# Causal ReLU attention, then windowed and token-routed attention, four batches of 512

A Trainium2 kernel in raw Bass, and a series of changes to it. Each change is traced through the code, then its result is given.

Each engine runs its own program, and semaphores order the engines while `drain` calls separate dependent instructions on one engine. The first stage is causal ReLU attention over 8 heads: the PE writes scores to banks 4 to 6, ACT and DVE turn them into `simA`, and sums accumulate in banks 0 to 3, while ACT and DVE also run routing steps on `RS`, `RU` and `RE`. The second stage is softmax attention in windows of 64 over head pairs. The third stage loops over `g` and `b`; each trip gathers six chunks of selected rows into the slots of `XN` by one-hot matmuls and handles seven windows, with window `w` using chunk `max(w - 1, 0)`. For each window the scores go through `pC`, a transpose into bank 7 and `pTC`, and a matmul with `XN` counted on `cax_out`.

## The inputs

The reference program's inputs, by name, type and shape:

~~~text
L0_attn_x: float32 [4, 512, 128]
L0_attn_Wq: float32 [8, 128, 128]
L0_attn_Wk: float32 [8, 128, 128]
L0_attn_Wv: float32 [8, 128, 128]
L0_ffn_ln_g: float32 [128]
L0_ffn_ln_b: float32 [128]
L0_ffn_w_qkv: float32 [3072, 128]
L0_ffn_w_lo: float32 [128, 1024]
L0_ffn_rt_q: float32 [2, 128]
L0_ffn_rt_kv: float32 [2, 128]
L0_ffn_qnorm_g: float32 [2, 128]
L0_ffn_cnorm_g: float32 [2, 128]
L0_ffn_null_kv: float32 [2, 2, 16, 1, 64]
L0_ffn_w_q: float32 [2, 1024, 128]
L0_ffn_w_kv: float32 [2, 2048, 128]
L0_ffn_w_out: float32 [2, 128, 1024]
~~~

## The kernel

This version passes the check below. Parts that the changes do not touch are left out, as marked.

~~~python
from contextlib import ExitStack
import numpy as np
import concourse.bass as bass
from concourse import mybir
P = 128
B, N, D = 4, 512, 128
BLK = N // P
NB = B * BLK
HA = 8
DH = 64
H = 16
PAIRS = H // 2
W = 64
NW = N // W
WQ = NW - 1
G = 2
NQ, NKV = 32, 128
NITER = 20
CTX = N - W
KV_W0 = 2
KV_ROWS = (WQ - KV_W0) * B * G
Q_ROWS = WQ * B * G
Q_AT = 64
NEG = -1.0e30
TAKEN = -3.0e38
EPS = [max(4.0 * 0.7**i, 0.03) for i in range(NITER + 1)]
LOWEST = -87.33655
SCALE = DH**-0.5
UNITS = 4
F32 = mybir.dt.float32
BF16 = mybir.dt.bfloat16
ALU = mybir.AluOpType
ACT = mybir.ActivationFunctionType
AX = mybir.AxisListType
def kv_row(w, g, b):
    return (w - KV_W0) * G * B + g * B + b
def q_row(w, g, b):
    return w * G * B + g * B + b
def shape_constants():
# ... lines 40 to 70 left out
    c["eps"] = np.tile(np.stack([1.0 / e, e]).astype(f)[None], (P, 1, 1))
    c["iota"] = np.tile(np.arange(1, P + 1, dtype=f), (P, 1))
# ... lines 73 to 76 left out
CONSTS = ["ident", "causal", "cos", "sin", "window", "rmask", "rinvk", "half", "eps", "iota", "own", "fold"]
def build(nc, dram, out):
    ctx = ExitStack()
    with ctx:
        def sb(name, shape, dt=F32):
            return ctx.enter_context(nc.sbuf_tensor(name, shape, dt))
        def sem(name):
            return ctx.enter_context(nc.semaphore(name))
# ... lines 85 to 112 left out
        NK = sb("NK", [P, G, H])
        NV = sb("NV", [H, G, D])
        wscr = sb("wscr", [P, 2, D])
        gscr = sb("gscr", [P, D])
        RS = sb("RS", [P, CTX])
        RU = sb("RU", [P, CTX])
        RE = sb("RE", [P, CTX])
# ... lines 120 to 131 left out
        EARLY = 14080
        early = sb("early", [P, EARLY])
        STAGE = 14720
        stage = sb("stage", [P, STAGE])
        def part(region, at, shape):
            size = int(np.prod(shape))
            names = "abcd"[:len(shape)]
            v = region[:, at:at + size]
            if len(shape) == 1:
                return v, at + size
            spec = f"p ({' '.join(names)}) -> p {' '.join(names)}"
            return v.rearrange(spec, **{n: s for n, s in zip(names, shape)}), at + size
# ... lines 144 to 189 left out
        assert o <= STAGE, o
        o = 0
        U, o = part(early, o, [WQ, H, NQ])
        axC, o = part(early, o, [H, WQ, NQ])
        pC, o = part(early, o, [2, 4, P])
        pTC, o = part(early, o, [2, 4 * P])
        XN, o = part(early, o, [4, D])
        XT, o = part(early, o, [2, P])
        OH, o = part(early, o, [2, 4, P])
        qsel, o = part(early, o, [G, B, 2 * P])
        qrep, o = part(early, o, [WQ, 4, NQ])
        ntmp, o = part(early, o, [WQ, H])
        assert o <= EARLY, o
        o = 0
# ... lines 204 to 221 left out
        ps = ctx.enter_context(nc.psum_tensor("ps", [P, 8, N], F32))
# ... lines 223 to 310 left out
        N_CONST = len(CONSTS) + 7
        def at_least(eng, s, n):
            if not isinstance(n, int) or n > 0:
                eng.wait_ge(s, n)
        def sweep(eng, n, body):
            body(0, True, False)
            with eng.Fori(1, n - 1) as i:
                body(i, False, False)
            body(n - 1, False, True)
        A_STEPS = [[(m, m * P, m * P, (m + 1) * P) for m in range(BLK)],
# ... lines 321 to 325 left out
        def _(sp):
# ... lines 327 to 334 left out
            sp.dma_start(qg[:], dram["qg"]).then_inc(s_const, 16)
            sp.dma_start(cg[:], dram["cg"].partition_broadcast(P)).then_inc(s_const, 16)
            sp.dma_start(rtq[:], dram["rt_q"]).then_inc(s_const, 16)
            sp.dma_start(rtk[:], dram["rt_kv"]).then_inc(s_const, 16)
            sp.dma_start(nkv[:], dram["null"]).then_inc(s_const, 16)
            sp.dma_start(aq[:], dram["Wq"].rearrange("h e d -> e h d")).then_inc(s_wa, 16)
            sp.dma_start(ak[:], dram["Wk"].rearrange("h e d -> e h d")).then_inc(s_wa, 16)
            sp.dma_start(bv, dram["bv"]).then_inc(s_wb, 16)
            sp.dma_start(bo, dram["bo"]).then_inc(s_wb, 16)
            for t, name in ((cq, "cq"), (ck, "ck"), (cv, "cv"), (co, "co")):
                sp.dma_start(t, dram[name]).then_inc(s_wc, 16)
            sp.dma_start(wvT, dram["WvT"]).then_inc(s_wv, 16)
            sp.dma_start(wqk, dram["wqk"]).then_inc(s_wqk, 16)
            ov = out.rearrange("b (k p) d -> p (b k) d", p=P)
            for b in range(B):
# ... lines 350 to 353 left out
        def _(pool):
# ... lines 355 to 372 left out
            pool.drain()
            pool.tensor_copy(identb[:], ident[:]).then_inc(s_rt, 1)
            for i, t in enumerate((nkb, nvb)):
                for hf in range(2):
                    rows = slice(hf * DH, (hf + 1) * DH)
                    pool.drain()
                    for g in range(G):
                        flat = t[rows, g].rearrange("p a b -> p (a b)")
                        last = pool.tensor_copy(flat[:, hf::H + 2], nkv[rows, i, g, :])
            last.then_inc(s_null, 1)
            pool.drain()
            pool.memset(zerob[:], 0.0)
            pool.tensor_copy(windowb[:], windowf[:]).then_inc(s_bf, 1)
            pool.wait_ge(prep_in, J_GA + 2)
            def head(h, first, last):
                if not first:
                    pool.wait_ge(y_out, 4 * h)
                pool.tensor_copy(gscr[:], GA[:, h, :]).then_inc(g_loaded, 1)
            sweep(pool, HA, head)
            pool.wait_ge(pv_done, 1)
            pool.memset(qbd, 0.0).then_inc(qbd_zero, 1)
            pool.memset(loc[:], 0.0).then_inc(loc_zero, 1)
            def add(p, b, ahead):
                u = 4 * p + b + ahead
                k = (b + ahead) % 2
                pool.wait_ge(roped, u + 1)
                at_least(pool, qkT_out, u - 1)
                pool.tensor_tensor(rot[:, k].rearrange("p a b -> p (a b)"),
                                   r1[:, k].rearrange("p a b c -> p (a b c)"),
                                   r2[:, k].rearrange("p a b c -> p (a b c)"), ALU.add).then_inc(rot_in, 1)
            def w2_load(p):
                if not isinstance(p, int) or p > 0:
                    pool.wait_ge(out_out, 4 * p)
                pool.tensor_copy(wscr[:], W2B[:, bass.ts(p, 2), :]).then_inc(w2_loaded, 1)
            add(0, 0, 0)
            add(0, 0, 1)
            def pair(p, first, last):
                for b in range(UNITS):
                    if not (last and b >= 2):
                        add(p, b, 2)
                    if b == 0:
                        w2_load(p)
# ... lines 415 to 417 left out
            for g in range(G):
                pool.wait_ge(qsel_in, B)
                with pool.Fori(0, B) as b:
                    pool.wait_ge(null_out, g * B + b)
                    src = qsel[:, g, bass.ds(b, 1), NQ:].rearrange("p o (w q) -> p (o w) q", q=NQ)
                    for r in range(4):
                        c = pool.tensor_copy(qrep[:, :, r, :], src)
                    c.then_inc(rep_in, 1)
        @block.tensor
        def _(pe):
            def bank(i, n=1):
                return ps[:, i] if n == 1 else ps[:, i:i + n]
            def job(k):
                at_least(pe, prep_in, k - 3)
                return bank(4 + k % 4)
# ... lines 433 to 451 left out
            for w in range(WQ):
                for b in range(B):
                    t = pe.matmul(ps[Q_AT:Q_AT + Q_ROWS, 1, 0:W], RTq[:, w * B + b, :],
                                  xnT[:, b, W * (w + 1):W * (w + 2)],
                                  start=(w == 0 and b == 0), stop=(w == WQ - 1 and b == B - 1))
            t.then_inc(logits, 1)
            pe.wait_ge(s_wa, 32)
            for j in range(2):
                to = job(J_GA + j)
                for k in range(4):
                    t = pe.matmul(to[:, k * D:(k + 1) * D], aq[:, 4 * j + k, :], ak[:, 4 * j + k, :],
                                  start=True, stop=True)
                t.then_inc(prep_out, 1)
            def products(j0, n, lhs, rhs):
                for j in range(n):
                    to = job(j0 + j)
                    for k in range(4):
                        h = 8 * (j // 2) + 2 * k + j % 2
                        rows = slice(DH * (h % 2), DH * (h % 2 + 1))
                        t = pe.matmul(to[:, k * D:(k + 1) * D], lhs[rows, h // 2, :], rhs[rows, h // 2, :],
                                      start=True, stop=True)
                    t.then_inc(prep_out, 1)
            pe.wait_ge(s_wb, 32)
            products(J_W2B, 4, bv, bo)
            pe.wait_ge(s_wc, 64)
            products(J_G2, 8, cq, ck)
            products(J_W2C, 8, cv, co)
            to = job(J_NULL)
            pe.wait_ge(s_null, 1)
            for g in range(G):
                for p in range(PAIRS):
                    pe.matmul(to[:, g * H:(g + 1) * H], cq[:, g * PAIRS + p, :], nkb[:, g, p, :],
                              start=(p == 0), stop=(p == PAIRS - 1))
                for p in range(PAIRS):
                    t = pe.matmul(to[0:H, P * (g + 1):P * (g + 2)], nvb[:, g, p, :], co[:, g * PAIRS + p, :],
                                  start=(p == 0), stop=(p == PAIRS - 1))
            t.then_inc(prep_out, 1)
            for j in range(7):
                to = job(J_XLN + j)
                for k in range(4):
                    b, w = divmod(4 * j + k, 7)
                    t = pe.transpose(to[:, k * P:(k + 1) * P], xlnT[:, b, W * w:W * w + P], ident[:])
                t.then_inc(prep_out, 1)
            pe.wait_ge(prep_in, J_END)
            pe.wait_ge(r_start, 1)
            pe.wait_ge(s_wv, 16)
            pe.wait_ge(s_bf, 1)
            for b in range(B):
                pe.matmul(bank(b), identb[:], zerob[:], start=True, stop=False)
            def a_y(h, b):
                u = 4 * h + b
                pe.wait_ge(g_loaded, h + 1)
                at_least(pe, v_in, u)
                pe.matmul(bank(7), gscr[:], xnT[:, b, :], start=True, stop=True).then_inc(y_out, 1)
            def a_v(h, b):
                u = 4 * h + b
                pe.wait_ge(y_in, u + 1)
                for k in range(BLK):
                    t = pe.matmul(ps[:, 7, k * D:(k + 1) * D], xnT[:, b, k * P:(k + 1) * P],
                                  wvT[:, bass.ds(h, 1), :].rearrange("p o d -> p (o d)"), start=True, stop=True)
                t.then_inc(v_out, 1)
            def a_scores(h, b, s):
                u = 4 * h + b
                if s == 0:
                    pe.wait_ge(y_in, u + 1)
                if s == 0:
                    at_least(pe, diag_in, u)
                else:
                    at_least(pe, relu_in, 2 * u + s - 2)
                for m, at, q0, q1 in A_STEPS[s]:
                    t = pe.matmul(ps[:, 4 + s, at:at + q1 - q0], xnT[:, b, m * P:(m + 1) * P],
                                  yT[:, b % 2, q0:q1], start=True, stop=True)
                t.then_inc(sc_out, 1)
            def a_sums(h, b, s):
                u = 4 * h + b
                if s == 0:
                    pe.wait_ge(v_in, u + 1)
                    pe.wait_ge(diag_in, u + 1)
                else:
                    pe.wait_ge(relu_in, 2 * u + s)
                for m, at, q0, q1 in A_STEPS[s]:
                    t = pe.matmul(ps[:, b, q0:q1], vN[:, b % 2, m, :], simA[:, b % 2, s, at:at + q1 - q0],
                                  start=False, stop=False, skip_group_check=True)
                return t
            a_y(0, 0)
            a_v(0, 0)
            def head(h, first, last):
                for b in range(UNITS):
                    nh, nb = (h, b + 1) if b < UNITS - 1 else (h + 1, 0)
                    more = not (last and b == UNITS - 1)
                    a_scores(h, b, 0)
                    if b > 0:
                        a_sums(h, b - 1, 2)
                    elif not first:
                        a_sums(h - 1, UNITS - 1, 2)
                    if more:
                        a_y(nh, nb)
                    a_scores(h, b, 1)
                    a_sums(h, b, 0)
                    if more:
                        a_v(nh, nb)
                    a_scores(h, b, 2)
                    a_sums(h, b, 1)
            sweep(pe, HA, head)
            a_sums(HA - 1, UNITS - 1, 2)
            for b in range(B):
                t = pe.matmul(bank(b), ident[:], xnT[:, b, :], start=False, stop=True)
            t.then_inc(pv_done, 1)
            pe.wait_ge(sT_in, B)
            pe.wait_ge(s_wqk, 16)
            pe.wait_ge(s_bf, 1)
            def b_project(p, b, ahead):
                u = 4 * p + b + ahead
                at_least(pe, roped, u)
                q, c = (p, b + ahead) if b + ahead < UNITS else (p + 1, b + ahead - UNITS)
                to = ps[:, 0:2].rearrange("p k (a n) -> p (k a) n", a=2)
                for k in range(BLK):
                    t = pe.matmul(to[:, k, :], xlnT[:, c, k * P:(k + 1) * P],
                                  wqk[:, bass.ds(q, 1), :].rearrange("p o n -> p (o n)"), start=True, stop=True)
                t.then_inc(qk_out, 1)
            def b_turn(p, b, ahead):
                u = 4 * p + b + ahead
                k = (b + ahead) % 2
                pe.wait_ge(rot_in, u + 1)
                at_least(pe, pT_in, u - 1)
                for i in range(2):
                    for t4 in range(BLK):
                        t = pe.transpose(ps[:, 2 + i, t4 * P:(t4 + 1) * P], rot[:, k, t4, i * P:(i + 1) * P],
                                         ident[:])
                t.then_inc(qkT_out, 1)
# ... lines 582 to 593 left out
            def b_turn_probs(p, b, ahead_turned):
                u = 4 * p + b
                pe.wait_ge(norm_in, u + 1)
                if ahead_turned:
                    pe.wait_ge(qkT_in, 3 * u + 6)
                for w in range(NW):
                    t = pe.transpose(ps[:, 2 + w // 4, (w % 4) * P:(w % 4 + 1) * P], pB[:, b % 2, w, :], ident[:])
                t.then_inc(pT_out, 1)
            def b_mix(p, b, i):
                u = 4 * p + b
                pe.wait_ge(pT_in, u + 1)
                at_least(pe, ax_in, 2 * u + i)
                for k in range(4):
                    w = 4 * i + k
                    t = pe.matmul(ps[:, 6, k * P:(k + 1) * P], xln[:, b * 7 + max(w - 1, 0), :],
                                  pTB[:, b % 2, w, :], start=True, stop=True)
                t.then_inc(ax_out, 1)
            def b_out(p, b):
                u = 4 * p + b
                pe.wait_ge(w2_loaded, p + 1)
                at_least(pe, loc_in, u)
                pe.wait_ge(ax_in, 2 * u + 2)
                for hf in range(2):
                    t = pe.matmul(ps[:, 7].rearrange("p (w q) -> p w q", q=W), wscr[:, hf, :],
                                  axB[:, b % 2, :, hf * W:(hf + 1) * W], start=(hf == 0), stop=(hf == 1))
                t.then_inc(out_out, 1)
# ... lines 620 to 622 left out
            pe.wait_ge(qbd_zero, 1)
            def pair(p, first, last):
                for b in range(UNITS):
                    before = (p, b - 1) if b > 0 else (None if first else (p - 1, UNITS - 1))
# ... lines 627 to 649 left out
            rows = slice(Q_AT, Q_AT + Q_ROWS)
            pe.transpose(ps[:, 5, 0:Q_ROWS], qhalf[rows, :], ident[rows, rows]).then_inc(code_out, 1)
            for b in range(B):
                pe.wait_ge(ohq_in, b + 1)
# ... lines 654 to 658 left out
            for g in range(G):
                with pe.Fori(0, B) as b:
                    it = b + g * B
                    def gather(k):
                        n = 1 if k == 0 else (k + 3) // 2
                        pe.wait_ge(xn_in, it * 6 + k)
                        if k > 0:
                            pe.wait_ge(oh_in, it * 5 + k)
                        for c in range(n):
                            rows = P if k == 0 else min(P, W * (k + 2) - c * P)
                            onehot = ident[:] if k == 0 else OH[0:rows, k % 2, c, :]
                            t = pe.matmul(ps[:, 4, 0:D], onehot,
                                          xhat[0:rows, bass.ds(b * BLK + c, 1), :].rearrange("p o d -> p (o d)"),
                                          start=(c == 0), stop=(c == n - 1))
                        t.then_inc(gx_out, 1)
                    def turn(k):
                        pe.wait_ge(xn_in, it * 6 + k + 1)
                        pe.wait_ge(xt_in, it * 6 + k)
                        if k == 0:
                            pe.wait_ge(null_in, it + 1)
                        pe.transpose(ps[:, 2, P:2 * P], XN[:, k % 4, :], ident[:]).then_inc(xt_out, 1)
                    def scores(w):
                        k, n = max(w - 1, 0), (W if w == 0 else P)
                        pe.wait_ge(xt_in, it * 6 + k + 1)
                        if w >= 2:
                            pe.wait_ge(cexp_in, it * WQ + w - 1)
                        for hg in range(4):
                            t = pe.matmul(ps[:, 5 + w % 2, hg * P:hg * P + n],
                                          U[:, w, 4 * hg:4 * hg + 4, :].rearrange("p h q -> p (h q)"),
                                          XT[:, k % 2, 0:n], start=True, stop=True)
                        t.then_inc(csim_out, 1)
                    for s in range(8):
                        if s == 0:
                            pe.wait_ge(cax_in, it * WQ)
                        elif s % 2 == 0:
                            pe.wait_ge(u_act, it * 4 + s // 2)
                        elif s > 1:
                            pe.wait_ge(u_dve, it * 4 + s // 2)
                        for i in range(2):
                            t = pe.matmul(ps[:, s % 2, i * WQ * NQ:(i + 1) * WQ * NQ], G2[:, g * H + 2 * s + i, :],
                                          qsel[:, g, bass.ds(b, 1), NQ:].rearrange("p o n -> p (o n)"),
                                          start=True, stop=True)
                        t.then_inc(u_out, 1)
                    pe.wait_ge(rep_in, it + 1)
                    pe.wait_ge(pnT_in, it)
                    for w in range(WQ):
                        t = pe.matmul(ps[:, 2, w * H:(w + 1) * H], qrep[:, w].rearrange("p r q -> p (r q)"),
                                      NK[:, g, :], start=True, stop=True)
                    t.then_inc(null_out, 1)
                    gather(0)
                    turn(0)
                    gather(1)
                    pe.wait_ge(u_act, it * 4 + 4)
                    pe.wait_ge(u_dve, it * 4 + 4)
                    scores(0)
                    for w in range(WQ):
                        if w + 1 < WQ:
                            scores(w + 1)
                        if w + 1 <= 5:
                            turn(w + 1)
                        if w + 2 <= 5:
                            gather(w + 2)
                        n = W if w == 0 else P
                        pe.wait_ge(cnorm_in, it * WQ + w + 1)
                        pe.wait_ge(cpT_in, it * WQ + w)
                        for hg in range(4):
                            t = pe.transpose(ps[:, 7, hg * P:(hg + 1) * P], pC[:, w % 2, hg, :], ident[:])
                        t.then_inc(cpT_out, 1)
                        pe.wait_ge(cpT_in, it * WQ + w + 1)
                        if w >= 2:
                            pe.wait_ge(cax_in, it * WQ + w - 1)
                        pe.matmul(ps[:, w % 2, :], XN[0:n, max(w - 1, 0) % 4, :], pTC[0:n, w % 2, :],
                                  start=True, stop=True).then_inc(cax_out, 1)
                    pe.wait_ge(pn16_in, it + 1)
                    for w in range(WQ):
                        t = pe.matmul(ps[0:H, 2, 256 + w * NQ:256 + (w + 1) * NQ],
                                      pn16[:, 4 * w:4 * w + 4, :].rearrange("p a b -> p (a b)"), fold[:],
                                      start=True, stop=True)
                    t.then_inc(pnT_out, 1)
                    pe.wait_ge(cout_in, it)
                    pe.wait_ge(cax_in, it * WQ + WQ)
                    for h in range(H):
                        pe.matmul(ps[:, 3, 0:WQ * NQ], W2C[:, g * H + h, :],
                                  axC[:, h].rearrange("p w q -> p (w q)"), start=(h == 0), stop=False)
                    pe.wait_ge(pnT_in, it + 1)
                    pe.matmul(ps[:, 3, 0:WQ * NQ], NV[:, g, :], pnT[:], start=False, stop=True).then_inc(cout_out, 1)
            pe.wait_ge(cout_in, G * B)
            for b in range(B):
# ... lines 747 to 766 left out
        def _(act):
# ... lines 768 to 777 left out
            def job(k):
                act.wait_ge(prep_out, k + 1)
                return ps[:, 4 + k % 4, :]
            for b in range(B):
                act.activation(xnT[:, b, :], job(b), ACT.Copy).then_inc(prep_in, 1)
            for b in range(B):
                act.activation(xlnT[:, b, :], job(4 + b), ACT.Identity, bias=lnb[:, 0:1],
                               scale=lng[:, 0:1]).then_inc(prep_in, 1)
            def evacuate(j0, n, to):
                for j in range(n):
                    act.activation(to[:, 4 * j:4 * j + 4, :], job(j0 + j).rearrange("p (a b) -> p a b", b=D),
                                   ACT.Copy).then_inc(prep_in, 1)
            evacuate(J_GA, 2, GA)
            def evacuate_products(j0, n, to):
                for j in range(n):
                    at = 8 * (j // 2) + j % 2
                    act.activation(to[:, at:at + 7:2, :], job(j0 + j).rearrange("p (a b) -> p a b", b=D),
                                   ACT.Copy).then_inc(prep_in, 1)
# ... lines 796 to 803 left out
            act.wait_ge(r_start, 1)
            def descend(i, first=False):
                if not first:
                    act.wait_ge(r_u, i)
                act.activation(RE[:], rmask[:] if first else RU[:], ACT.Exp, scale=eps[:, 0, bass.ds(i, 1)],
                               accum_out=rsum[:])
                act.drain()
                act.activation(rln[:], rsum[:], ACT.Ln, scale=rinvk[:, 0:1]).then_inc(r_l, 1)
            def a_y(h, b):
                act.wait_ge(y_out, 4 * h + b + 1)
                act.activation(yT[:, b % 2, :], ps[:, 7, :], ACT.Copy).then_inc(y_in, 1)
            def a_relu(h, b, s):
                act.wait_ge(sc_out, 3 * (4 * h + b) + s + 1)
                n = (N, 2 * P)[s - 1]
                act.activation(simA[:, b % 2, s, 0:n], ps[:, 4 + s, 0:n], ACT.Relu,
                               scale=1.0 / N).then_inc(relu_in, 1)
            a_y(0, 0)
            def head(h, first, last):
                for b in range(UNITS):
                    if not (last and b == UNITS - 1):
                        a_y(*((h, b + 1) if b < UNITS - 1 else (h + 1, 0)))
                    a_relu(h, b, 1)
                    a_relu(h, b, 2)
                    if first and b in (1, 2):
                        descend(b - 1, first=(b == 1))
                    if not first and not last and b < 3:
                        descend(3 * h - 1 + b)
            sweep(act, HA, head)
            act.wait_ge(pv_done, 1)
            for b in range(B):
                act.activation(sT[:, b, :], ps[:, b, :], ACT.Copy).then_inc(sT_in, 1)
            def b_turned(p, b, ahead):
                u = 4 * p + b + ahead
                act.wait_ge(qkT_out, u + 1)
                at_least(act, sim_out, u)
                q = ps[:, 2, :].rearrange("p (w q) -> p w q", q=W)
                act.activation(kT, ps[:, 3, :], ACT.Copy).then_inc(qkT_in, 1)
                for hf in range(2):
                    rows = slice(DH * hf, DH * (hf + 1))
                    act.activation(qbd[rows, :, W * hf:W * (hf + 1)], q[rows], ACT.Copy,
                                   scale=SCALE).then_inc(qkT_in, 1)
            def b_exp(p, b, i):
                u = 4 * p + b
                if i == 0:
                    act.wait_ge(max_in, u + 1)
                    at_least(act, pT_out, u - 1)
                for w in range(4 * i, 4 * i + 4):
                    t = act.activation(pB[:, b % 2, w, :], ps[:, 4 + w // 4, (w % 4) * P:(w % 4 + 1) * P], ACT.Exp,
                                       bias=nmB[:, b % 2, w:w + 1], accum_out=rsB[:, b % 2, w:w + 1])
                if i == 1:
                    t.then_inc(exp_in, 1)
            def b_mixed(p, b, i):
                u = 4 * p + b
                act.wait_ge(ax_out, 2 * u + i + 1)
                if i == 0:
                    at_least(act, out_out, u - 1)
                act.activation(axB[:, b % 2, 4 * i:4 * i + 4, :],
                               ps[:, 6, :].rearrange("p (w n) -> p w n", n=P), ACT.Copy).then_inc(ax_in, 1)
            act.wait_ge(qbd_zero, 1)
            b_turned(0, 0, 0)
            def pair(p, first, last):
                for b in range(UNITS):
                    before = (p, b - 1) if b > 0 else (None if first else (p - 1, UNITS - 1))
                    b_exp(p, b, 0)
                    if before:
                        b_mixed(*before, 0)
                    b_exp(p, b, 1)
                    if before:
                        b_mixed(*before, 1)
                    if not (last and b == UNITS - 1):
                        b_turned(p, b, 1)
# ... lines 875 to 878 left out
            for g in range(G):
                with act.Fori(0, B) as b:
                    it = b + g * B
                    def turned(k):
                        act.wait_ge(xt_out, it * 6 + k + 1)
                        act.activation(XT[:, k % 2, :], ps[:, 2, P:2 * P], ACT.Copy).then_inc(xt_in, 1)
                    def probs(w):
                        n = W if w == 0 else P
                        act.wait_ge(cmax_in, it * WQ + w + 1)
                        if w >= 2:
                            act.wait_ge(cpT_out, it * WQ + w - 1)
                        for hg in range(4):
                            act.activation(pC[:, w % 2, hg, 0:n], ps[:, 5 + w % 2, hg * P:hg * P + n], ACT.Exp,
                                           bias=nmC[:, w % 2, hg:hg + 1], accum_out=rsC[:, w % 2, hg:hg + 1])
                        act.activation(pnC[:, w % 2, :], dnC[:, w % 2, :], ACT.Exp).then_inc(cexp_in, 1)
                    for s in range(0, 8, 2):
                        act.wait_ge(u_out, it * 8 + s + 1)
                        act.activation(U[:, :, 2 * s:2 * s + 2, :].rearrange("p w h q -> p h w q"),
                                       ps[:, 0, 0:2 * WQ * NQ].rearrange("p (h w q) -> p h w q", h=2, q=NQ),
                                       ACT.Copy, scale=SCALE).then_inc(u_act, 1)
                    turned(0)
                    probs(0)
                    for w in range(WQ):
# ... lines 902 to 906 left out
                        act.activation(axC[:, :, w, :], ps[:, w % 2, :].rearrange("p (h q) -> p h q", q=NQ),
                                       ACT.Copy).then_inc(cax_in, 1)
                    act.wait_ge(pnT_out, it + 1)
                    act.activation(pnT[:], ps[0:H, 2, 256:256 + WQ * NQ], ACT.Copy).then_inc(pnT_in, 1)
            for b in range(B):
                act.wait_ge(ft_out, b + 1)
# ... lines 913 to 922 left out
        def _(dve):
            def rsqrt_step(n0, n1):
                r, v, t = rs3[:, n0:n1], var3[:, n0:n1], tmp3[:, n0:n1]
                dve.tensor_tensor(t, r, r, ALU.mult)
                dve.drain()
                dve.tensor_tensor(t, t, v, ALU.mult)
                dve.drain()
                dve.tensor_scalar(t, t, -0.5, 1.5, ALU.mult, ALU.add)
                dve.drain()
                dve.tensor_tensor(r, r, t, ALU.mult)
                dve.drain()
# ... lines 934 to 953 left out
            dve.tensor_scalar(var3[:, 1, :], tmp3[:, 0, :], 1e-5, None, ALU.add)
            dve.tensor_scalar(var3[:, 2, :], tmp3[:, 0, :], 1e-24 / D, 2.0**40, ALU.max, ALU.mult).then_inc(s_var, 1)
            dve.wait_ge(s_ln, 2)
            rsqrt_step(1, 3)
# ... lines 958 to 977 left out
            def new_bound(i):
                dve.wait_ge(r_l, i + 1)
                dve.tensor_scalar(rna[:], rln[:], eps[:, 1, bass.ds(i, 1)], rm[:, 0:1], ALU.mult, ALU.add)
                dve.drain()
            def descend(i):
                new_bound(i - 1)
                dve.tensor_tensor(rm[:], rsmax[:], rna[:], ALU.min)
                dve.drain()
                dve.tensor_scalar(RU[:], RS[:], rna[:, 0:1], rm[:, 0:1], ALU.min, ALU.subtract).then_inc(r_u, 1)
            def pick(rows, n):
                dve.max(rm8[rows, :], RU[rows, 0:n])
                dve.drain()
                dve.match_replace(RU[rows, 0:n], rm8[rows, :], RU[rows, 0:n], TAKEN)
                dve.drain()
            def a_v(h, b):
                dve.wait_ge(v_out, 4 * h + b + 1)
                dve.tensor_copy(vN[:, b % 2], ps[:, 7, :].rearrange("p (k d) -> p k d", d=D)).then_inc(v_in, 1)
            def a_diag(h, b):
                dve.wait_ge(sc_out, 3 * (4 * h + b) + 1)
                blocks = lambda t: t.rearrange("p (m n) -> p m n", n=P)
                dve.scalar_tensor_tensor(out=blocks(simA[:, b % 2, 0, :]), in0=blocks(ps[:, 4, :]), scalar=0.0,
                                         in1=causal[:].unsqueeze(1).broadcast_to([P, BLK, P]),
                                         op0=ALU.max, op1=ALU.mult).then_inc(diag_in, 1)
            a_v(0, 0)
            def head(h, first, last):
                for b in range(UNITS):
                    a_diag(h, b)
                    if not (last and b == UNITS - 1):
                        a_v(*((h, b + 1) if b < UNITS - 1 else (h + 1, 0)))
                    if first and b == 2:
                        descend(1)
                    if not first and not last and b < 3:
                        descend(3 * h - 1 + b)
                    if last:
                        if b == 0:
                            new_bound(NITER - 1)
                            dve.tensor_scalar(RU[:], RS[:], rna[:, 0:1], 0.0, ALU.subtract, ALU.min)
                            dve.drain()
                            dve.tensor_scalar(RU[:], RU[:], 1.0 / EPS[NITER], LOWEST, ALU.mult, ALU.max)
                            dve.drain()
                        for _ in range(NKV // 8 // UNITS):
                            pick(slice(0, KV_ROWS), CTX)
                        pick(qrows, W)
            sweep(dve, HA, head)
            assert NQ // 8 == UNITS
            dve.tensor_scalar(RS[:], RU[:], TAKEN / 2, None, ALU.is_lt)
            dve.drain()
            dve.memset(RU[:], 1.0)
            dve.drain()
            dve.tensor_tensor_scan(RE[:], RU[:], RS[:], 0.0, ALU.mult, ALU.add)
            dve.drain()
            dve.scalar_tensor_tensor(out=RE[:], in0=RE[:], scalar=half[:, 0:1], in1=RS[:], op0=ALU.add, op1=ALU.mult)
            dve.drain()
# ... lines 1031 to 1034 left out
            def b_rope(p, b, ahead):
                u = 4 * p + b + ahead
                k, c = (b + ahead) % 2, (b + ahead) % UNITS
                dve.wait_ge(qk_out, u + 1)
                at_least(dve, rot_in, u - 1)
                src = ps[:, 0:2].rearrange("p k (a h e) -> p (k a) h e", a=2, e=DH)
                e2 = DH // 2
# ... lines 1042 to 1046 left out
            def b_max(p, b):
                dve.wait_ge(sim_out, 4 * p + b + 1)
                dve.tensor_reduce(nmB[:, b % 2, :], ps[:, 4:6].rearrange("p k (w n) -> p (k w) n", n=P), AX.X,
                                  ALU.max, negate=True).then_inc(max_in, 1)
            def b_norm(p, b):
                dve.wait_ge(exp_in, 4 * p + b + 1)
                dve.reciprocal(riB[:], rsB[:, b % 2, :])
                dve.drain()
                dve.tensor_tensor(pB[:, b % 2], pB[:, b % 2], riB[:].unsqueeze(2).broadcast_to([P, NW, P]),
                                  ALU.mult).then_inc(norm_in, 1)
            def b_probs(p, b):
                u = 4 * p + b
                dve.wait_ge(pT_out, u + 1)
                at_least(dve, ax_out, 2 * u - 2)
                dve.tensor_copy(pTB[:, b % 2], ps[:, 2:4].rearrange("p k (w n) -> p (k w) n", n=P)).then_inc(pT_in, 1)
            def b_add(p, b):
                dve.wait_ge(out_out, 4 * p + b + 1)
                dve.tensor_tensor(loc[:, b, :], loc[:, b, :], ps[:, 7, :], ALU.add).then_inc(loc_in, 1)
            dve.wait_ge(pv_done, 1)
            dve.wait_ge(loc_zero, 1)
            b_rope(0, 0, 0)
            b_rope(0, 0, 1)
            def pair(p, first, last):
                for b in range(UNITS):
                    before = (p, b - 1) if b > 0 else (None if first else (p - 1, UNITS - 1))
                    b_max(p, b)
                    if not (last and b >= 2):
                        b_rope(p, b, 2)
                    b_norm(p, b)
                    if before:
                        b_add(*before)
                    b_probs(p, b)
            sweep(dve, PAIRS, pair)
            b_add(PAIRS - 1, UNITS - 1)
            dve.wait_ge(code_out, 1)
            dve.memset(pC[:, 0], 0.0)
            dve.tensor_copy(kvcode[:, 0:3, :], ps[:, 4, 0:3 * KV_ROWS].rearrange("p (c r) -> p c r", c=3))
            dve.tensor_copy(kvcode[0:W, 3, :], ps[0:W, 4, 3 * KV_ROWS:4 * KV_ROWS])
            dve.tensor_copy(qrow_t[:], ps[:, 5, 0:Q_ROWS])
            dve.drain()
            gb = G * B
            dve.tensor_copy(qcode[:, 0, :], qrow_t[:, 0:gb])
# ... lines 1089 to 1113 left out
            for g in range(G):
                with dve.Fori(0, B) as b:
                    it = b + g * B
                    def onehots(k):
                        dve.wait_ge(gx_out, it * 6 + k - 1)
                        n = (k + 3) // 2
                        for c in range(n):
                            rows = min(P, W * (k + 2) - c * P)
                            col = (k + 1 - KV_W0) * gb + g * B
                            t = dve.tensor_scalar(OH[0:rows, k % 2, c, :], iota[0:rows, :],
                                                  kvcode[0:rows, c, bass.ds(b + col, 1)], None, ALU.is_equal)
                        t.then_inc(oh_in, 1)
                    def gathered(k):
                        dve.wait_ge(gx_out, it * 6 + k + 1)
                        dve.tensor_tensor(XN[:, k % 4, :], ps[:, 4, 0:D], cg[:, g, :], ALU.mult).then_inc(xn_in, 1)
                    def maxima(w):
                        n = W if w == 0 else P
                        dve.wait_ge(csim_out, it * WQ + w + 1)
                        nm = nmC[:, w % 2, :]
                        null = nsC[:, 4 * w:4 * w + 4]
                        dve.tensor_reduce(nm, ps[:, 5 + w % 2, :].rearrange("p (h n) -> p h n", n=P)[:, :, 0:n], AX.X,
                                          ALU.max, negate=True)
                        dve.drain()
                        dve.tensor_tensor(nm, nm, null, ALU.min)
                        dve.drain()
                        dve.tensor_tensor(dnC[:, w % 2, :], nm, null, ALU.subtract).then_inc(cmax_in, 1)
                    def norms(w):
                        n = W if w == 0 else P
                        dve.wait_ge(cexp_in, it * WQ + w + 1)
                        dve.tensor_tensor(riC[:], rsC[:, w % 2, :], pnC[:, w % 2, :], ALU.add)
                        dve.drain()
                        dve.reciprocal(riC[:], riC[:])
                        dve.drain()
                        dve.tensor_tensor(pnall[:, 4 * w:4 * w + 4], pnC[:, w % 2, :], riC[:], ALU.mult)
                        dve.tensor_tensor(pC[:, w % 2, :, 0:n], pC[:, w % 2, :, 0:n],
                                          riC[:].unsqueeze(2).broadcast_to([P, 4, n]), ALU.mult).then_inc(cnorm_in, 1)
                    for s in range(1, 8, 2):
                        dve.wait_ge(u_out, it * 8 + s + 1)
                        dve.tensor_scalar(U[:, :, 2 * s:2 * s + 2, :].rearrange("p w h q -> p h w q"),
                                          ps[:, 1, 0:2 * WQ * NQ].rearrange("p (h w q) -> p h w q", h=2, q=NQ),
                                          SCALE, None, ALU.mult).then_inc(u_dve, 1)
                    dve.wait_ge(null_out, it + 1)
                    dve.tensor_tensor(ntmp, ps[:, 2, 0:WQ * H].rearrange("p (w h) -> p w h", h=H),
                                      own[:].unsqueeze(1).broadcast_to([P, WQ, H]), ALU.mult)
                    dve.drain()
                    dve.tensor_reduce(nsC[:], ntmp.rearrange("p w (a b) -> p (w a) b", b=4), AX.X, ALU.add,
                                      negate=True)
                    dve.drain()
                    dve.tensor_scalar(nsC[:], nsC[:], SCALE, None, ALU.mult).then_inc(null_in, 1)
# ... lines 1163 to 1167 left out
                    for w in range(WQ):
# ... lines 1169 to 1178 left out
                        n = W if w == 0 else P
                        dve.tensor_copy(pTC[0:n, w % 2, :], ps[0:n, 7, :]).then_inc(cpT_in, 1)
                    dve.drain()
                    dve.tensor_tensor(pn16[:], pnall[:].unsqueeze(2).broadcast_to([P, WQ * 4, 4]),
                                      own[:, 0:4].unsqueeze(1).broadcast_to([P, WQ * 4, 4]),
                                      ALU.mult).then_inc(pn16_in, 1)
                    dve.wait_ge(cout_out, it + 1)
                    dve.tensor_copy(oT[:, bass.ds(b, 1), 0, g, NQ:].rearrange("p o s -> p (o s)"), ps[:, 3, 0:NQ])
# ... lines 1187 to 1206 left out
def kernel(L0_attn_x, L0_attn_Wq, L0_attn_Wk, L0_attn_Wv, L0_ffn_ln_g, L0_ffn_ln_b, L0_ffn_w_qkv, L0_ffn_w_lo,
# ... lines 1208 to 1232 left out
    dram = {k[3:]: nc.dram_tensor(k, v.shape, mybir.dt.from_np(v.dtype), kind="ExternalInput").ap()
            for k, v in arrays.items()}
    out = nc.dram_tensor("out", (B, N, D), F32, kind="ExternalOutput").ap()
# ... lines 1236 to 1239 left out
~~~

## The check

Each version is built for the chip and then run in the instruction-level simulator with its race detector on. The run must end, and the outputs must be finite and agree with the reference within bounds. A version can fail by a data race (a PSUM bank conflict among them), a semaphore race, a deadlock, NaN or inf, wrong values, a read of memory that it has not written, or a refusal by the build. The simulator fills memory that was never written with NaN and refuses most reads of bytes that still belong to an earlier tile.

## Change 1, to the kernel above

This one passes the check and is taken as given; a later change starts from it.

~~~diff
--- before.py
+++ after.py
@@ -1079,7 +1079,6 @@
             sweep(dve, PAIRS, pair)
             b_add(PAIRS - 1, UNITS - 1)
             dve.wait_ge(code_out, 1)
-            dve.memset(pC[:, 0], 0.0)
             dve.tensor_copy(kvcode[:, 0:3, :], ps[:, 4, 0:3 * KV_ROWS].rearrange("p (c r) -> p c r", c=3))
             dve.tensor_copy(kvcode[0:W, 3, :], ps[0:W, 4, 3 * KV_ROWS:4 * KV_ROWS])
             dve.tensor_copy(qrow_t[:], ps[:, 5, 0:Q_ROWS])
~~~

## Change 2, to the kernel above

~~~diff
--- before.py
+++ after.py
@@ -466,7 +466,7 @@
                 for j in range(n):
                     to = job(j0 + j)
                     for k in range(4):
-                        h = 8 * (j // 2) + 2 * k + j % 2
+                        h = 4 * j + k
                         rows = slice(DH * (h % 2), DH * (h % 2 + 1))
                         t = pe.matmul(to[:, k * D:(k + 1) * D], lhs[rows, h // 2, :], rhs[rows, h // 2, :],
                                       start=True, stop=True)
@@ -477,7 +477,7 @@
             products(J_G2, 8, cq, ck)
             products(J_W2C, 8, cv, co)
             to = job(J_NULL)
-            pe.wait_ge(s_null, 1)
+            pe.wait_ge(s_null, 16 * 8)
             for g in range(G):
                 for p in range(PAIRS):
                     pe.matmul(to[:, g * H:(g + 1) * H], cq[:, g * PAIRS + p, :], nkb[:, g, p, :],
@@ -492,12 +492,12 @@
                     b, w = divmod(4 * j + k, 7)
                     t = pe.transpose(to[:, k * P:(k + 1) * P], xlnT[:, b, W * w:W * w + P], ident[:])
                 t.then_inc(prep_out, 1)
+            STEPS = [[(0, 0)], [(1, 0), (3, 384)], [(2, 0)]]
             pe.wait_ge(prep_in, J_END)
             pe.wait_ge(r_start, 1)
-            pe.wait_ge(s_wv, 16)
-            pe.wait_ge(s_bf, 1)
-            for b in range(B):
-                pe.matmul(bank(b), identb[:], zerob[:], start=True, stop=False)
+            pe.wait_ge(s_wa, 48)
+            for b in range(B):
+                pe.matmul(bank(b), ident[:], xnT[:, b, :], start=True, stop=False)
             def a_y(h, b):
                 u = 4 * h + b
                 pe.wait_ge(g_loaded, h + 1)
@@ -514,24 +514,23 @@
                 u = 4 * h + b
                 if s == 0:
                     pe.wait_ge(y_in, u + 1)
-                if s == 0:
-                    at_least(pe, diag_in, u)
-                else:
-                    at_least(pe, relu_in, 2 * u + s - 2)
-                for m, at, q0, q1 in A_STEPS[s]:
-                    t = pe.matmul(ps[:, 4 + s, at:at + q1 - q0], xnT[:, b, m * P:(m + 1) * P],
-                                  yT[:, b % 2, q0:q1], start=True, stop=True)
+                at_least(pe, relu_in, 3 * u + s - 2)
+                at_least(pe, diag_in, 3 * u + s - 2)
+                for m, at in STEPS[s]:
+                    n = N - P * m
+                    t = pe.matmul(ps[:, 4 + s, at:at + n], xnT[:, b, m * P:(m + 1) * P],
+                                  yT[:, b % 2, m * P:N], start=True, stop=True)
                 t.then_inc(sc_out, 1)
-            def a_sums(h, b, s):
+            def a_sums(h, b, s, last=False):
                 u = 4 * h + b
                 if s == 0:
                     pe.wait_ge(v_in, u + 1)
-                    pe.wait_ge(diag_in, u + 1)
-                else:
-                    pe.wait_ge(relu_in, 2 * u + s)
-                for m, at, q0, q1 in A_STEPS[s]:
-                    t = pe.matmul(ps[:, b, q0:q1], vN[:, b % 2, m, :], simA[:, b % 2, s, at:at + q1 - q0],
-                                  start=False, stop=False, skip_group_check=True)
+                pe.wait_ge(relu_in, 3 * u + s + 1)
+                pe.wait_ge(diag_in, 3 * u + s + 1)
+                for m, at in STEPS[s]:
+                    n = N - P * m
+                    t = pe.matmul(ps[:, b, m * P:N], vN[:, b % 2, m, :], simA[:, b % 2, s, at:at + n],
+                                  start=False, stop=last, skip_group_check=True)
                 return t
             a_y(0, 0)
             a_v(0, 0)
@@ -541,7 +540,7 @@
                     more = not (last and b == UNITS - 1)
                     a_scores(h, b, 0)
                     if b > 0:
-                        a_sums(h, b - 1, 2)
+                        a_sums(h, b - 1, 2, last)
                     elif not first:
                         a_sums(h - 1, UNITS - 1, 2)
                     if more:
@@ -553,12 +552,9 @@
                     a_scores(h, b, 2)
                     a_sums(h, b, 1)
             sweep(pe, HA, head)
-            a_sums(HA - 1, UNITS - 1, 2)
-            for b in range(B):
-                t = pe.matmul(bank(b), ident[:], xnT[:, b, :], start=False, stop=True)
-            t.then_inc(pv_done, 1)
+            a_sums(HA - 1, UNITS - 1, 2, True).then_inc(pv_done, 1)
             pe.wait_ge(sT_in, B)
-            pe.wait_ge(s_wqk, 16)
+            pe.wait_ge(s_wb, 48)
             pe.wait_ge(s_bf, 1)
             def b_project(p, b, ahead):
                 u = 4 * p + b + ahead
~~~

On the PE alone, the head order in `products`, several semaphore thresholds, the score steps and the place where `xnT` is added to the banks are changed. Two things are to be checked: whether the increments on `s_null`, `s_wa`, `s_wb`, `relu_in` and `diag_in` can reach the new thresholds, and whether `evacuate_products` stores each product at the head index `4 * j + k` gives it.

`last.then_inc(s_null, 1)` runs once, against a wait for 128. `s_wa` and `s_wb` each get two DMA increments of 16 in the printed lines, which make 32 against 48. `relu_in` grows by 2 per unit and `diag_in` by 1, against `3 * u + s + 1`. The first three waits cannot be met by these counts, and at `a_sums(0, 0, 1)` `diag_in` stands at 1 against 2, but all these waits stand behind the first `products` call in the PE's program.

`evacuate_products` stores job `j` at `at:at + 7:2`, so job 0 fills heads 0, 2, 4 and 6. With `h = 4 * j + k` that job computes heads 0, 1, 2 and 3, so heads 1 to 3 are misplaced.

The same formula breaks earlier still. `4 * j` is even, so `h % 2` equals `k % 2`, and `rows` alternates between `0:64` and `64:128` inside one `to`. In `products(J_W2B, 4, bv, bo)`, the matmuls for `k = 0` and `k = 1` are different row tiles, both write all 128 partitions of one bank, and no wait stands between them. The Trainium skill's page "PSUM — Partial Sum Buffer" gives such writes into one bank and quadrant as a collision, so the second matmul of job 0 conflicts with the first.

Verdict: it fails with a data race.

Result: the version failed with a data race.

~~~text
PsumBankConflict: PSUM bank conflict (core 0): PE WRITE(ps) and the earlier PE WRITE(ps) both use PSUM bank 6, partitions 0-31, and nothing orders them: the earlier instruction is PE instruction #73 and engine PE is only synchronized with PE instructions through #28. PSUM collision: two Tensor Engine matmuls from different row tiles (stationary operands at SBUF partitions 0 and 64, tiling mode 64x128) write the same PSUM bank quadrant (partitions 0-127 and 0-127) without ordering. The PE array runs different row tiles of one tiling mode concurrently; on trn2 this is NRT error 1004 (PSUM_COLLISION) at 4 or more fp32 columns per matmul and silently wrong sums at 1-2 columns. Order the two with a semaphore wait, or put them on different banks. (neuron-cc's scheduler fences such pairs, in a pass concourse does not run; Tile serializes the accesses to each PSUM bank.)
[cut]
~~~

## Change 3, on top of change 1

~~~diff
--- before.py
+++ after.py
@@ -193,7 +193,7 @@
         axC, o = part(early, o, [H, WQ, NQ])
         pC, o = part(early, o, [2, 4, P])
         pTC, o = part(early, o, [2, 4 * P])
-        XN, o = part(early, o, [4, D])
+        XN, o = part(early, o, [3, D])
         XT, o = part(early, o, [2, P])
         OH, o = part(early, o, [2, 4, P])
         qsel, o = part(early, o, [G, B, 2 * P])
@@ -676,7 +676,7 @@
                         pe.wait_ge(xt_in, it * 6 + k)
                         if k == 0:
                             pe.wait_ge(null_in, it + 1)
-                        pe.transpose(ps[:, 2, P:2 * P], XN[:, k % 4, :], ident[:]).then_inc(xt_out, 1)
+                        pe.transpose(ps[:, 2, P:2 * P], XN[:, k % 3, :], ident[:]).then_inc(xt_out, 1)
                     def scores(w):
                         k, n = max(w - 1, 0), (W if w == 0 else P)
                         pe.wait_ge(xt_in, it * 6 + k + 1)
@@ -722,12 +722,12 @@
                         pe.wait_ge(cnorm_in, it * WQ + w + 1)
                         pe.wait_ge(cpT_in, it * WQ + w)
                         for hg in range(4):
-                            t = pe.transpose(ps[:, 7, hg * P:(hg + 1) * P], pC[:, w % 2, hg, :], ident[:])
+                            t = pe.transpose(ps[0:n, 7, hg * P:(hg + 1) * P], pC[:, w % 2, hg, 0:n], ident[:])
                         t.then_inc(cpT_out, 1)
                         pe.wait_ge(cpT_in, it * WQ + w + 1)
                         if w >= 2:
                             pe.wait_ge(cax_in, it * WQ + w - 1)
-                        pe.matmul(ps[:, w % 2, :], XN[0:n, max(w - 1, 0) % 4, :], pTC[0:n, w % 2, :],
+                        pe.matmul(ps[:, w % 2, :], XN[0:n, max(w - 1, 0) % 3, :], pTC[0:n, w % 2, :],
                                   start=True, stop=True).then_inc(cax_out, 1)
                     pe.wait_ge(pn16_in, it + 1)
                     for w in range(WQ):
@@ -1021,7 +1021,6 @@
             sweep(dve, HA, head)
             assert NQ // 8 == UNITS
             dve.tensor_scalar(RS[:], RU[:], TAKEN / 2, None, ALU.is_lt)
-            dve.drain()
             dve.memset(RU[:], 1.0)
             dve.drain()
             dve.tensor_tensor_scan(RE[:], RU[:], RS[:], 0.0, ALU.mult, ALU.add)
@@ -1124,7 +1123,7 @@
                         t.then_inc(oh_in, 1)
                     def gathered(k):
                         dve.wait_ge(gx_out, it * 6 + k + 1)
-                        dve.tensor_tensor(XN[:, k % 4, :], ps[:, 4, 0:D], cg[:, g, :], ALU.mult).then_inc(xn_in, 1)
+                        dve.tensor_tensor(XN[:, k % 3, :], ps[:, 4, 0:D], cg[:, g, :], ALU.mult).then_inc(xn_in, 1)
                     def maxima(w):
                         n = W if w == 0 else P
                         dve.wait_ge(csim_out, it * WQ + w + 1)
~~~

`XN` goes to three slots, the `pC` transposes cover only `0:n`, and the `drain` between the `tensor_scalar` reading `RU` and the memset of `RU` is removed. Two things are to be checked: whether the memset cannot overwrite `RU` before the `tensor_scalar` has read it, and whether `gathered(w + 2)` writes its `XN` slot only after window `w`'s matmul has read it.

`dve.tensor_scalar(RS[:], RU[:], TAKEN / 2, None, ALU.is_lt)` reads all 448 columns of `RU`, and `dve.memset(RU[:], 1.0)` now follows directly and writes the same columns. Neither carries a semaphore wait, and the remaining `dve.drain()` comes after the memset. The Trainium skill's page "VectorE: DVE Perf Modes" calls the gap after each operation a start-to-start gap, not a visibility fence, and lets an instruction that is not held start earlier. The memset has no inputs, `RS` and `RU` both start at partition 0, and the scalar is an immediate, so nothing holds it. The write of `RU` is unordered against the read: a data race in which an entry could become 1.0 before it is compared.

`gather(w + 2)` precedes window `w`'s matmul on the PE, and `gathered(w + 2)` waits only for `gx_out`. With three slots, `gathered(3)` writes slot 0, which window 1 still reads. That second fault lies in the routed loops, behind `sweep(dve, PAIRS, pair)`; the DVE meets the memset first.

Verdict: it fails with a data race.

Result: the version failed with a data race.

~~~text
RaceCondition: Single-core race (core 0)
WRITE(RU) without proper synchronization with prior op READ(RU) which is DVE instruction #264, but this WRITE is only synchronized with DVE instructions through #263.
Prior Instruction I-3650 : DVE TensorScalarPtr out=[dt.float32@RS_set:[[448, 128], [1, 448]]] in=[dt.float32@RU_set:[[448, 128], [1, 448]], -150000000000000000000000000000000000000] op0=AluOpType.is_lt reverse0=False op1=AluOpType.bypass reverse1=False apply_transpose=False is_tensor_scalar_addr=False is_scalar_tensor_tensor=False is_tensor_tensor_scan=False negate_second_output=False 
Current Instruction I-3651 : DVE Memset out=[dt.float32@RU_set:[[448, 128], [1, 448]]] mode=Const constant=1065353216 
~~~

## Change 4, to the kernel above

~~~diff
--- before.py
+++ after.py
@@ -722,7 +722,7 @@
                         pe.wait_ge(cnorm_in, it * WQ + w + 1)
                         pe.wait_ge(cpT_in, it * WQ + w)
                         for hg in range(4):
-                            t = pe.transpose(ps[:, 7, hg * P:(hg + 1) * P], pC[:, w % 2, hg, :], ident[:])
+                            t = pe.transpose(ps[0:n, 7, hg * P:(hg + 1) * P], pC[:, w % 2, hg, 0:n], ident[:])
                         t.then_inc(cpT_out, 1)
                         pe.wait_ge(cpT_in, it * WQ + w + 1)
                         if w >= 2:
~~~

The PE transposes of `pC` now read only columns `0:n` and write only partitions `0:n` of bank 7, where before they covered all `P`. Two things are to be checked: whether the output `ps[0:n, 7, ...]` matches the shape that a transpose of `pC[:, w % 2, hg, 0:n]` with `ident` produces, and whether every later reader of bank 7 and `pTC` stays within rows `0:n`.

`pC[:, w % 2, hg, 0:n]` has 128 partitions and `n` columns, and a transpose is `in.T @ identity` with the 128 by 128 `ident`. The result is `n` rows by 128 columns, exactly `ps[0:n, 7, hg * P:(hg + 1) * P]`. For `w = 0`, `n` is 64; for the six other windows it is 128 and the instruction is the old one. `probs` and `norms` write columns `0:n` of the same `pC` slot, and the wait on `cnorm_in` at `it * WQ + w + 1` puts the transposes behind them.

The DVE copies `ps[0:n, 7, :]` into `pTC[0:n, w % 2, :]`, and the PE multiplies `XN[0:n, ...]` with `pTC[0:n, w % 2, :]`. In window 0 both stop at row 64, so rows 64 to 127 of bank 7, which are no longer written, have no reader. Window 1's transposes then write all 128 rows, once `cpT_in` shows that window 0's copy has finished. The fourth transpose still carries the single increment of `cpT_out`, so every count stands.

Verdict: it passes the check.

Result: the version passed the check.
